# A change to a kernel

A Trainium2 kernel in raw Bass. Each change is traced through the code before it is run; then its result is given, and at the end why.

## The inputs

From the reference program:

~~~python
kernel_name = 'mk_flamingo_gated_d1_seqx_r8_8a0301'
~~~

The reference program's inputs, by name, type and shape:

~~~text
x: float32 [128, 64, 128]
ctx_1024: float32 [128, 64, 128]
g_xattn: float32 [1]
g_ffn: float32 [1]
L0_xattn_W_q: float32 [128, 128]
L0_xattn_b_q: float32 [128]
L0_xattn_W_k: float32 [128, 128]
L0_xattn_b_k: float32 [128]
L0_xattn_W_v: float32 [128, 128]
L0_xattn_b_v: float32 [128]
L0_xattn_W_o: float32 [128, 128]
L0_xattn_b_o: float32 [128]
L0_ffn_w_red: float32 [128, 16]
L0_ffn_wg: float32 [8, 16]
L0_ffn_W1: float32 [8, 128, 256]
L0_ffn_b1: float32 [8, 256]
L0_ffn_W2: float32 [8, 256, 128]
L0_ffn_b2: float32 [8, 128]
~~~

## The kernel

This version passes the check below. Parts that the changes do not touch are left out, as marked.

~~~python
from contextlib import ExitStack
import concourse.bass as bass
from concourse import mybir
ALU = mybir.AluOpType
ACT = mybir.ActivationFunctionType
F32 = mybir.dt.float32
BF16 = mybir.dt.bfloat16
U32 = mybir.dt.uint32
I32 = mybir.dt.int32
AX_X = mybir.AxisListType.X
P = 128
D = 128
H = 16
DK = D // H
S = 64
B = 128
N = B * S
UNIT = P
CU = 4
CT = CU * UNIT
NC_ = N // CT
NU = N // UNIT
GH = 8
G = H // GH
HR = P // GH
CJ = 4
EPS = 1e-5
ISC = float(DK) ** -0.5
NE = 8
GD = 16
HID = 256
HH = HID // P
NT = N // P + NE
RW = D + 4
R_RSTD, R_MEAN, R_GATE, R_ID = D, D + 1, D + 2, D + 3
ROWS = N + P
UA = CU * (NC_ - 4)
NB = 8
def gated_block(nc, x, ctx_in, g_xattn, g_ffn, W_q, b_q, W_k, b_k, W_v, b_v, W_o, b_o, w_red, wg, W1, b1, W2, b2, out):
    es = ExitStack()
    with es:
        def sb(name, shape, dt=F32):
            return es.enter_context(nc.sbuf_tensor(name, shape, dt))
        def pb(name, shape, dt=F32):
            return es.enter_context(nc.psum_tensor(name, shape, dt))
        def sem(name):
            return es.enter_context(nc.semaphore(name))
        x_t = x.rearrange("(t two) s d -> (two s) t d", two=2)
        c_t = ctx_in.rearrange("(t two) s d -> (two s) t d", two=2)
        out_rows = out.rearrange("b s d -> (b s) d")
        records = nc.dram_tensor("records", [NE * ROWS + P, RW], F32, kind="Internal").ap()
        ident = sb("ident", [P, P])
        w16 = sb("w16", [P, 2, G, GH, HR])
        wv = sb("wv", [P, D])
        wo = sb("wo", [P, 2, CJ, D])
        b16 = sb("b16", [P, 2, G])
        hmask = sb("hmask", [P, GH])
        one = sb("one", [1, 1])
        bv = sb("bv", [P, D])
        tgbo = sb("tgbo", [P, D])
        gx = sb("gx", [P, 1])
        tg = sb("tg", [P, 1])
        ksum = sb("ksum", [P, 32])
        mhalf = sb("mhalf", [P, CU])
        tri = sb("tri", [P, P], BF16)
        ones = sb("ones", [P, P], BF16)
        rank = sb("rank", [P, NE])
        ebase = sb("ebase", [P, NE])
        carry = sb("carry", [P, NE])
        oh = sb("oh", [P, NU, NE], BF16)
        blank = sb("blank", [P, RW])
        tgf = sb("tgf", [P, 1])
        gf = sb("gf", [P, 1])
        wred = sb("wred", [P, GD])
        wgs = sb("wgs", [NE, GD])
        wgn = sb("wgn", [NE, GD])
        wgT = sb("wgT", [GD, NE])
        nrm = sb("nrm", [NE, 4])
        wc = sb("wc", [P, NE])
        b1c = sb("b1c", [P, NE, HH])
        eid = sb("eid", [P, NT], I32)
        pos = sb("pos", [P, NU], U32)
        XR = sb("XR", [P, NU, RW])
        X = XR[:, :, 0:D]
        XC = [sb(f"XC{i}", [P, CU, D]) for i in range(2)]
        C = [sb(f"C{i}", [P, CU, D]) for i in range(2)]
        st = sb("st", [P, CU, 6])
        mv = sb("mv", [P, CU, 2])
        ve = sb("ve", [P, CU])
        rstd = sb("rstd", [P, CU])
        gst = sb("gst", [P, CU, 6])
        gmv = sb("gmv", [P, CU, 2])
        gve = sb("gve", [P, CU])
        grstd = sb("grstd", [P, CU])
        wmean = sb("wmean", [GD, 2])
        lg = sb("lg", [P, NU, NE])
        xn = sb("xn", [P, CU, D])
        xT = sb("xT", [P, CT])
        cT = sb("cT", [P, CT])
        Q16 = [sb(f"Q16{i}", [P, G, CT]) for i in range(2)]
# ... lines 101 to 105 left out
        V = [sb(f"V{i}", [P, CU, H, 32]) for i in range(2)]
        mx = sb("mx", [P, CU, G, GH, HR])
        PT = [sb(f"PT{i}", [P, H, S]) for i in range(2)]
        rec = sb("rec", [P, CJ * S])
        OT = [sb(f"OT{i}", [P, CJ, S]) for i in range(2)]
        key, ta, tb = (V[0][:, i].rearrange("p h r -> p (h r)").rearrange("p (u e) -> p u e", e=NE) for i in range(3))
        wq, wk, bo, b1s = (PT[0][:, 2 * i:2 * i + 2, :].rearrange("p h q -> p (h q)") for i in range(4))
        b1s = b1s[0:NE * HH, :]
        token = pos[:, :].bitcast(I32)
        wredT = PT[1][0:GD, 2 * G * P // S:2 * G * P // S + P // S, :].rearrange("p h q -> p (h q)")
        brow = PT[1][0:1, 0:2 * G * P // S, :].rearrange("p h q -> p (h q)").rearrange("p (i g h r) -> p i g h r", i=2, g=G, h=GH)
        wg2 = PT[1][0:NE, H - 1, 0:GD]
        small = PT[0][:, :, :].rearrange("p h q -> p (h q)")
        kd0 = Kd[0][:, :, :, :].rearrange("p g h t -> p (g h t)").bitcast(F32)
        kd1 = Kd[1][:, :, :, :].rearrange("p g h t -> p (g h t)").bitcast(F32)
# ... lines 121 to 123 left out
        at = NE * D
# ... lines 125 to 132 left out
        at = RW * NB
# ... lines 134 to 144 left out
        s1p = [pb(f"s1p{i}", [P, 512]) for i in range(2)]
        pvp = pb("pvp", [P, 512])
        m0 = pb("m0", [P, 512])
        m1 = pb("m1", [P, 512])
# ... lines 149 to 156 left out
        qd_a = sem("qd_a")
        setup_v = sem("setup_v")
        setup_a = sem("setup_a")
        setup_p = sem("setup_p")
        setup_t = sem("setup_t")
        stats = sem("stats")
# ... lines 163 to 184 left out
        pv_ps = sem("pv_ps")
        rec_ok = sem("rec_ok")
        ot_ok = sem("ot_ok")
        o_ps = sem("o_ps")
# ... lines 189 to 231 left out
        NW = 5 + 2 * CJ + 3 + 4
        def steps(eng, step):
            def at(s):
                step(s, s % 2, s < NC_, 1 <= s <= NC_, 2 <= s <= NC_ + 1, s >= 3)
            for s in range(4):
                at(s)
            with eng.Fori(2, NC_ // 2 - 1, 1) as i:
                for p in range(2):
                    step(2 * i + p, p, True, True, True, True)
            for s in range(NC_ - 2, NC_ + 3):
                at(s)
        def settle(eng):
            eng.sem_inc(passed, 1)
        def kd_count(s, p):
            return 256 * ((s + 1) // 2) if isinstance(s, int) else 128 * (s + p)
        def tiles(eng, step):
            for k in range(NB):
                step(k, k, min(k, 2), True)
            with eng.Fori(1, NT // NB, 1) as i:
                for q in range(NB):
                    step(NB * i + q, q, 2, True)
            for k in range(NT, NT + 2):
                step(k, k % NB, 3 if k > NT else 2, False)
        block = es.enter_context(nc.Block())
        @block.sync
        def _(sp):
# ... lines 258 to 261 left out
            for i, b_ in enumerate((b_q, b_k)):
                sp.dma_start(brow[:, i, :, :, 0:DK], b_.rearrange("(o g h d) -> o g h d", o=1, g=G, h=GH)).then_inc(w_in, 16)
            for b in range(2):
                for j in range(CJ):
                    r = 32 * j + HR * b
                    sp.dma_start(wo[r:r + DK, b], W_o.rearrange("(j g d) n -> j d g n", j=CJ, g=4)[j]).then_inc(w_in, 16)
            sp.dma_start(bv[:, :], b_v.rearrange("(o n) -> o n", o=1).to_broadcast([P, D])).then_inc(w_in, 16)
            sp.dma_start(bo[:, :], b_o.rearrange("(o n) -> o n", o=1).to_broadcast([P, D])).then_inc(w_in, 16)
# ... lines 270 to 277 left out
            def step(s, p, proj, peak, attend, gate):
# ... lines 279 to 282 left out
                if proj:
# ... lines 284 to 288 left out
                    for g in range(G):
                        for h in range(GH):
                            r = slice(HR * h, HR * h + DK)
                            sp.dma_start(Kd[p][r, g, h, :], kb[r, g, :]).then_inc(kd_in[p], 16)
                if not isinstance(s, int) or s + 2 < NC_:
# ... lines 294 to 302 left out
                sp.dma_start(w2[:, e], W2.rearrange("e (m p) c -> e p m c", m=HH)[e]).then_inc(we_in, 16)
            sp.dma_start(b2r, b2.rearrange("(o e) c -> o e c", o=1)).then_inc(we_in, 16)
            sp.wait_ge(bpos_ok, 1)
            for e in range(NE):
                r = sp.value_load(bpos[0:1, e:e + 1], min_val=0, max_val=NE * ROWS)
                sp.dma_start(records[bass.ds(r, P), :], blank[:, :]).then_inc(blank_out, 16)
            sp.wait_ge(fill_ok, 16)
            sp.wait_ge(blank_out, 16 * NE)
            sp.wait_ge(rec_out, 16 * NU)
            sp.wait_ge(row_ok, 1)
            def load(i, q):
                if not isinstance(i, int):
                    sp.wait_ge(scat[q], (i - q) * (16 // NB))
                    settle(sp)
                r = sp.value_load(row[0:1, bass.ds(i, 1)], min_val=0, max_val=NE * ROWS)
                sp.dma_start(rr[q], records[bass.ds(r, P), :]).then_inc(r_in[q], 16)
            for q in range(NB):
                load(q, q)
            with sp.Fori(1, NT // NB, 1) as k:
                for q in range(NB):
                    load(NB * k + q, q)
            for q in range(NB):
                sp.wait_ge(scat[q], 16 * (NT // NB))
        @block.gpsimd
        def _(pool):
            nc.gpsimd.memset(brow[:, :, :, :, :], 0.0).then_inc(pool_step, 1)
            nc.gpsimd.memset(one[:, :], 1.0)
            nc.gpsimd.memset(mhalf[:, :], -0.5)
            nc.gpsimd.memset(wo[:, :, :, :], 0.0)
            pool.wait_ge(pool_step, 1)
            nc.gpsimd.memset(brow[:, 1, :, :, DK:DK + 1], 1.0).then_inc(memset_done, 1)
            nc.gpsimd.memset(ident[:, :], 0.0).then_inc(pool_step, 1)
            pool.wait_ge(pool_step, 2)
            nc.gpsimd.affine_select(out=ident[:, :], in_=ident[:, :], compare_op=ALU.not_equal, fill=1.0, base=0,
                                    pattern=[[-1, P]], channel_multiplier=1).then_inc(setup_p, 1)
            nc.gpsimd.memset(V[0][:, :, :, :], 0.0)
            nc.gpsimd.memset(V[1][:, :, :, :], 0.0).then_inc(setup_p, 1)
            nc.gpsimd.memset(mx[:, :, :, :, :], 0.0)
            nc.gpsimd.memset(Kd[0][:, :, :, :].bitcast(U32), 0)
            nc.gpsimd.memset(Kd[1][:, :, :, :].bitcast(U32), 0).then_inc(memset_done, 1)
            nc.gpsimd.memset(hmask[:, :], 1.0).then_inc(hm_ok, 1)
            pool.wait_ge(hm_ok, 1)
            nc.gpsimd.affine_select(out=hmask[:, :], in_=hmask[:, :], compare_op=ALU.is_ge, fill=0.0, base=0,
                                    pattern=[[-HR, GH]], channel_multiplier=1).then_inc(hm_ok, 1)
            pool.wait_ge(hm_ok, 2)
            nc.gpsimd.affine_select(out=hmask[:, :], in_=hmask[:, :], compare_op=ALU.is_ge, fill=0.0, base=HR - 1,
                                    pattern=[[HR, GH]], channel_multiplier=-1).then_inc(hm_ok, 1)
            nc.gpsimd.memset(tri[:, :], 1.0)
            nc.gpsimd.memset(ones[:, :], 1.0)
            nc.gpsimd.memset(blank[:, :], 0.0)
            for e in range(NE):
                nc.gpsimd.memset(rank[:, e:e + 1], float(NE - e))
                nc.gpsimd.memset(ebase[:, e:e + 1], float(ROWS * e))
            nc.gpsimd.iota(token[:, :], pattern=[[P, NU]], base=0, channel_multiplier=1).then_inc(pchain, 1)
            pool.wait_ge(pchain, 1)
            nc.gpsimd.affine_select(out=tri[:, :], in_=tri[:, :], compare_op=ALU.is_gt, fill=0.0, base=0,
                                    pattern=[[1, P]], channel_multiplier=-1)
            nc.gpsimd.tensor_copy(XR[:, :, R_ID].bitcast(I32), token[:, :])
            nc.gpsimd.memset(blank[:, R_ID:R_ID + 1].bitcast(I32), N).then_inc(pchain, 1)
            pool.wait_ge(pchain, 2)
            pool.dma_start(records[NE * ROWS:NE * ROWS + P, :], blank[:, :]).then_inc(fill_ok, 16)
            pool.wait_ge(nrm_ok, 1)
            nc.gpsimd.tensor_tensor(nrm[:, 1:2], nrm[:, 0:1], nrm[:, 3:4], ALU.pow).then_inc(nrm_ok, 1)
            pool.wait_ge(setup_a, 1)
            pool.wait_ge(w_in, 16 * NW)
            nc.gpsimd.tensor_scalar(tgbo[:, :], bo[:, :], tg[:, 0:1], None, ALU.mult).then_inc(pool_step, 1)
            pool.wait_ge(pool_step, 3)
            def norm(c, p):
                pool.wait_ge(stats, c + 1)
                nc.gpsimd.tensor_tensor(rstd[:, :], ve[:, :], mhalf[:, :], ALU.pow).then_inc(rstd_ok, 1)
                pool.wait_ge(rstd_ok, c + 1)
                if not isinstance(c, int) or c >= 1:
                    pool.wait_ge(xT_ps, c)
                settle(pool)
                for u in range(CU):
                    i = nc.gpsimd.tensor_scalar(xn[:, u, :], XC[p][:, u, :],
# ... lines 379 to 385 left out
            def gate_norm(c):
                pool.wait_ge(g_stat, c + 1)
                nc.gpsimd.tensor_tensor(grstd[:, :], gve[:, :], mhalf[:, :], ALU.pow).then_inc(g_rstd, 1)
                pool.wait_ge(g_rstd, c + 1)
                settle(pool)
                nc.gpsimd.tensor_copy(XR[:, bass.ds(CU * c, CU), R_MEAN], gmv[:, :, 0])
                nc.gpsimd.tensor_copy(XR[:, bass.ds(CU * c, CU), R_RSTD], grstd[:, :]).then_inc(g_pay, 1)
            def send(first, last):
                for u in range(first, last):
                    nc.gpsimd.indirect_dma_start(out=records, out_offset=bass.IndirectOffsetOnAxis(ap=pos[:, u:u + 1], axis=0),
                                                 in_=XR[:, u, :], in_offset=None).then_inc(rec_out, 16)
            def step(s, p, proj, peak, attend, gate):
                if gate:
# ... lines 399 to 402 left out
                    pool.wait_ge(x1_ok, CU * (s - 2))
                    settle(pool)
                    nc.gpsimd.tensor_copy(XC[p][:, :, :], X[:, bass.ds(CU * (s - 3), CU), :]).then_inc(g_cp, 1)
                    gate_norm(s - 3)
# ... lines 407 to 422 left out
            def scatter(i, q):
                pool.wait_ge(f_out, i + 1)
                settle(pool)
                nc.gpsimd.indirect_dma_start(
                    out=out_rows, out_offset=bass.IndirectOffsetOnAxis(ap=rr[q][:, R_ID:R_ID + 1].bitcast(U32), axis=0),
                    in_=fo[q], in_offset=None, bounds_check=N - 1, oob_is_err=False).then_inc(scat[q], 16)
            def tstep(k, q, head, tail):
                if head >= 2:
                    scatter(k - 2, (q + NB - 2) % NB)
            tiles(pool, tstep)
        @block.scalar
        def _(act):
# ... lines 435 to 441 left out
            def gate_exp(first, last, k):
                act.wait_ge(diff_ok, k)
                nc.scalar.activation(lg[:, first:last, :], lg[:, first:last, :], ACT.Exp).then_inc(ex_ok, 1)
            def exp(s, u):
                c = s - 2
                for g in range(G):
                    act.wait_ge(s2_ps, 2 * CU * c + 2 * u + g + 1)
                    if u < 2:
                        if not isinstance(s, int) or s >= 3:
                            act.wait_ge(pv_ps, CU * c + u - 1)
                    else:
                        act.wait_ge(pv_ps, CU * c + u - 1)
                    nc.scalar.activation(PT[u % 2][:, GH * g:GH * g + GH, :], s2p[g][:, :].rearrange("p (h q) -> p h q", h=GH),
                                         ACT.Exp).then_inc(pt_ok, 1)
            def step(s, p, proj, peak, attend, gate):
# ... lines 457 to 483 left out
                    if isinstance(s, int) and s == 1:
                        act.wait_ge(hm_ok, 3)
                    act.wait_ge(qm_ok, 2 * s)
                    for h in range(GH):
                        a = nc.scalar.activation(Qd[1 - p][:, 1, h, :], Q16[1 - p][:, 1, :], ACT.Copy, scale=hmask[:, h:h + 1])
                    a.then_inc(qd_a, 1)
                if proj:
                    for g, m in enumerate(s1p):
                        act.wait_ge(q_ps, 2 * s + g + 1)
                        nc.scalar.activation(qb[:, g, :], m[:, :], ACT.Identity, bias=b16[:, 0, g:g + 1],
                                             scale=ISC).then_inc(qb_ok, 1)
                    for g, m in enumerate(s1p):
                        nc.scalar.activation(Q16[p][:, g, :], m[:, :], ACT.Identity, bias=b16[:, 0, g:g + 1],
                                             scale=ISC).then_inc(q_sb, 1)
            steps(act, step)
            gate_exp(UA, NU, 2)
            act.wait_ge(eid_ok, 1)
            act.wait_ge(we_in, 16 * (2 + NE))
            def stage(k, q):
                p = q % 2
                e = act.value_load(eid[0:1, bass.ds(k, 1)], min_val=0, max_val=NE - 1)
                if not isinstance(k, int) or k >= 2:
                    act.wait_ge(f_g, k - 1)
                nc.scalar.activation(w1s[p], w1[:, bass.ds(e, 1), :].rearrange("p o h -> p (o h)"), ACT.Copy)
                nc.scalar.activation(b1t[p], b1c[:, bass.ds(e, 1), :].rearrange("p o m -> p (o m)"), ACT.Copy).then_inc(f_w, 1)
            def tstep(k, q, head, tail):
                if tail:
                    stage(k, q)
                if head >= 1 and (tail or k == NT):
                    i, p = k - 1, 1 - q % 2
                    act.wait_ge(f_h, i + 1)
                    for m in range(HH):
                        a = nc.scalar.activation(fh[p][:, m, :], s1p[p][:, P * m:P * m + P], ACT.Gelu, bias=b1t[p][:, m:m + 1])
                    a.then_inc(f_g, 1)
            tiles(act, tstep)
        @block.vector
        def _(dve):
            nc.vector.memset(ksum[:, :], 0.0).then_inc(setup_v, 1)
            dve.wait_ge(setup_v, 1)
            nc.vector.memset(ksum[0:S, 0:HR], 1.0)
            nc.vector.memset(ksum[S:P, HR:2 * HR], 1.0)
            nc.vector.memset(w16[:, :, :, :, :], 0.0).then_inc(setup_v, 1)
            dve.wait_ge(setup_v, 2)
            dve.wait_ge(w_in, 16 * NW)
            nc.vector.tensor_copy(w16[:, 0, :, :, 0:DK], wq[:, :].rearrange("p (g h d) -> p g h d", g=G, h=GH))
            nc.vector.tensor_copy(w16[:, 1, :, :, 0:DK], wk[:, :].rearrange("p (g h d) -> p g h d", g=G, h=GH)).then_inc(setup_v, 1)
            def stat(c, p):
                dve.wait_ge(x_in[p], 16 * (c // 2) + 16 if isinstance(c, int) else 8 * (c - p) + 16)
                if not isinstance(c, int) or c >= 1:
                    dve.wait_ge(xn_ok, c)
                for u in range(CU):
                    i = nc.vector.bn_stats(st[:, u, :], XC[p][:, u, :])
                i.then_inc(stat_step, 1)
                dve.wait_ge(stat_step, 2 * c + 1)
                settle(dve)
                for u in range(CU):
                    i = nc.vector.bn_aggr(mv[:, u, :], st[:, u, :])
                i.then_inc(stat_step, 1)
                dve.wait_ge(stat_step, 2 * c + 2)
                nc.vector.tensor_scalar_add(ve[:, :], mv[:, :, 1], EPS).then_inc(stats, 1)
            def peak_of(s, u):
                for g in range(G):
                    dve.wait_ge(s1_ps, 2 * CU * (s - 1) + 2 * u + g + 1)
                    if u == 0 and g == 0 and (not isinstance(s, int) or s >= 2):
                        dve.wait_ge(mT_ps, 2 * s - 2)
                    nc.vector.tensor_reduce(mx[:, u, g, :, DK], s1p[g][:, :].rearrange("p (h k) -> p h k", h=GH),
                                            AX_X, ALU.max).then_inc(mx_ok, 1)
            def norm_of(s, u):
                n = CU * (s - 2) + u
                dve.wait_ge(pv_ps, n + 1)
                nc.vector.reciprocal(rec[:, :], pvp[:, CJ * S:2 * CJ * S]).then_inc(rec_ok, 1)
                dve.wait_ge(rec_ok, n + 1)
                if u >= 2 or not isinstance(s, int) or s >= 3:
                    dve.wait_ge(o_ps, n - 1)
                nc.vector.tensor_tensor(OT[u % 2][:, :, :].rearrange("p g q -> p (g q)"), pvp[:, 0:CJ * S], rec[:, :],
                                        ALU.mult).then_inc(ot_ok, 1)
            def x1_of(s, u):
                n = CU * (s - 2) + u
                dve.wait_ge(o_ps, n + 1)
                dve.wait_ge(xb_ok, s - 1)
                xu = X[:, bass.ds(n, 1), :].rearrange("p o d -> p (o d)")
                nc.vector.scalar_tensor_tensor(out=xu, in0=m2[:, 0:D], scalar=tg[:, 0:1], in1=xu,
                                               op0=ALU.mult, op1=ALU.add).then_inc(x1_ok, 1)
            vc = [0]
            def link(i):
                vc[0] += 1
                i.then_inc(chain, 1)
                dve.wait_ge(chain, vc[0])
            nc.vector.memset(nrm[:, 3:4], 0.5)
            link(nc.vector.tensor_tensor(wg2, wgs[:, :], wgs[:, :], ALU.mult))
            nc.vector.tensor_reduce(nrm[:, 0:1], wg2, AX_X, ALU.add).then_inc(nrm_ok, 1)
            dve.wait_ge(nrm_ok, 2)
            link(nc.vector.tensor_scalar_max(nrm[:, 2:3], nrm[:, 1:2], 1e-4))
            link(nc.vector.reciprocal(nrm[:, 0:1], nrm[:, 2:3]))
            nc.vector.tensor_scalar(wgn[:, :], wgs[:, :], nrm[:, 0:1], None, ALU.mult).then_inc(wgn_ok, 1)
            dve.wait_ge(setup_t, 2)
            nc.vector.tensor_copy(b1c[:, :, :].rearrange("p e m -> p (e m)"), s1p[0][:, 0:NE * HH])
            link(nc.vector.tensor_copy(wredT[:, :], m1[0:GD, 0:P]))
            link(nc.vector.tensor_reduce(wmean[:, 0:1], wredT[:, :], AX_X, ALU.add))
            link(nc.vector.tensor_scalar_mul(wmean[:, 1:2], wmean[:, 0:1], 1.0 / D))
            nc.vector.tensor_scalar(wredT[:, :], wredT[:, :], wmean[:, 1:2], None, ALU.subtract).then_inc(wgT_ok, 1)
            dve.wait_ge(setup_t, 3)
            nc.vector.tensor_copy(wgT[:, :], m2[0:GD, 0:NE]).then_inc(wgT_ok, 1)
            dve.wait_ge(setup_t, 4)
            nc.vector.tensor_copy(wc[:, :], pvp[:, 0:NE]).then_inc(wc_ok, 1)
            def gate_stat(c):
                dve.wait_ge(x1_ok, CU * c + CU)
                if not isinstance(c, int) or c >= 1:
                    dve.wait_ge(g_pay, c)
                settle(dve)
                for u in range(CU):
                    i = nc.vector.bn_stats(gst[:, u, :], X[:, bass.ds(CU * c + u, 1), :].rearrange("p o d -> p (o d)"))
                i.then_inc(gs1, 1)
                dve.wait_ge(gs1, 2 * c + 1)
                settle(dve)
                for u in range(CU):
                    i = nc.vector.bn_aggr(gmv[:, u, :], gst[:, u, :])
# ... lines 601 to 603 left out
            def gate_keep(c):
                dve.wait_ge(g_lg, c + 1)
                dve.wait_ge(g_pay, c + 1)
                cu = bass.ds(CU * c, CU)
                nc.vector.tensor_tensor(lg[:, cu, :], pvp[:, 0:CU * NE].rearrange("p (u e) -> p u e", e=NE),
                                        XR[:, cu, R_RSTD:R_RSTD + 1].to_broadcast([P, CU, NE]), ALU.mult).then_inc(g_lgv, 1)
            def route(first, last, k, ky, ta, tb, cols):
# ... lines 611 to 613 left out
                def wide(ap):
                    return ap.rearrange("p (u o) -> p u o", o=1).to_broadcast([P, n, NE])
                def per_expert(ap):
                    return ap.rearrange("p (o e) -> p o e", o=1).to_broadcast([P, n, NE])
# ... lines 618 to 622 left out
                link(nc.vector.tensor_reduce(cols[2], ex, AX_X, ALU.max))
                link(nc.vector.reciprocal(cols[3], cols[1]))
                link(nc.vector.tensor_tensor(cols[4], cols[2], cols[3], ALU.mult))
                dve.wait_ge(setup_a, 4)
# ... lines 627 to 632 left out
                inside, tot = ex, ky
                nc.vector.tensor_copy(inside, pvp[:, 0:n * NE].rearrange("p (u e) -> p u e", e=NE))
                nc.vector.tensor_copy(tot, m2[:, 0:n * NE].rearrange("p (u e) -> p u e", e=NE))
                nc.vector.tensor_copy(ta, m2[:, 0:n * NE].rearrange("p (u e) -> p u e", e=NE)).then_inc(cnt_rd, 1)
# ... lines 637 to 654 left out
            def step(s, p, proj, peak, attend, gate):
                if peak:
                    peak_of(s, 0)
                if gate:
                    gate_stat(s - 3)
                if peak:
                    peak_of(s, 1)
                if isinstance(s, int) and s == NC_ - 1:
                    dve.wait_ge(xb_ok, s)
                    dve.wait_ge(g_tr, s - 3)
                    dve.wait_ge(cT_ps, s)
                    dve.wait_ge(xT_ps, s + 1)
                    m = UA * NE
                    route(0, UA, 1, *[t[:, 0:m].rearrange("p (u e) -> p u e", e=NE) for t in early],
                          [early[i // 2][:, m + UA * (i % 2):m + UA * (i % 2) + UA] for i in range(6)])
                if attend:
                    norm_of(s, 0)
                if peak:
                    peak_of(s, 2)
                if attend:
                    norm_of(s, 1)
                    x1_of(s, 0)
                if peak:
                    peak_of(s, 3)
                if proj and (not isinstance(s, int) or s + 1 < NC_):
                    stat(s + 1, 1 - p)
                if attend:
                    norm_of(s, 2)
                    x1_of(s, 1)
                if peak:
                    for g, m in enumerate(s1p):
                        dve.wait_ge(mT_ps, 2 * (s - 1) + g + 1)
                        nc.vector.tensor_tensor(Q16[1 - p][:, g, :], Q16[1 - p][:, g, :], m[:, :],
                                                ALU.subtract).then_inc(qm_ok, 1)
                if attend:
                    norm_of(s, 3)
                if proj:
                    dve.wait_ge(v_ps, s + 1)
                    if isinstance(s, int) and s < 2:
                        dve.wait_ge(setup_p, 2)
                    for b in range(2):
                        r = slice(S * b, S * b + S)
                        i = nc.vector.tensor_tensor(
                            V[p][r, :, :, HR * b:HR * b + DK],
                            m0[r, :].rearrange("p (u h d) -> p u h d", u=CU, h=H),
                            bv[r, :].rearrange("p (o h d) -> p o h d", o=1, h=H).to_broadcast([S, CU, H, DK]), ALU.add)
                    i.then_inc(v_sb, 1)
                if attend:
                    x1_of(s, 2)
                if peak:
                    dve.wait_ge(qm_ok, 2 * s - 1)
                    if isinstance(s, int) and s == 1:
                        dve.wait_ge(hm_ok, 3)
                    for h in range(GH):
                        i = nc.vector.tensor_scalar(Qd[1 - p][:, 0, h, :], Q16[1 - p][:, 0, :], hmask[:, h:h + 1], None, ALU.mult)
                    i.then_inc(qd_v, 1)
                if attend:
                    x1_of(s, 3)
                if gate:
                    gate_keep(s - 3)
            steps(dve, step)
            wide_col = [small[:, i * NU:i * NU + NU] for i in range(6)]
            total = route(UA, NU, 2, key, ta, tb, wide_col)
            tl = lambda n: small[:, (6 + n) * NU:(6 + n) * NU + NE]
            nc.vector.tensor_tensor(bpos, total, ebase[:, :], ALU.add).then_inc(bpos_ok, 1)
            link(nc.vector.tensor_scalar_add(tl(0).bitcast(I32), total, float(P - 1)))
            link(nc.vector.tensor_single_scalar(tl(1).bitcast(I32), tl(0).bitcast(I32), 7, ALU.arith_shift_right))
            nc.vector.tensor_copy(tl(2), tl(1).bitcast(I32))
            link(nc.vector.tensor_copy(tl(3), tl(1).bitcast(I32)))
            c, d, k = 3, 4, 1
            while k < NE:
                nc.vector.tensor_copy(tl(d)[:, 0:k], tl(c)[:, 0:k])
                link(nc.vector.tensor_tensor(tl(d)[:, k:NE], tl(c)[:, k:NE], tl(c)[:, 0:NE - k], ALU.add))
                c, d, k = d, c, 2 * k
            link(nc.vector.tensor_scalar(tl(5), tl(2), float(-P), float(ROWS), ALU.mult, ALU.add))
            dve.wait_ge(tile_ok, 2)
            link(nc.vector.tensor_tensor(
                cmpt, tl(c).rearrange("p (o e) -> p o e", o=1).to_broadcast([P, NT, NE]),
# ... lines 733 to 743 left out
            def ft_norm(i, q):
                p = q % 2
                if isinstance(i, int):
                    dve.wait_ge(r_in[q], 16 * (i // NB) + 16)
                else:
                    dve.wait_ge(r_in[q], (i - q) * (16 // NB) + 16)
                nc.vector.tensor_scalar(fx[p], rr[q][:, 0:D], rr[q][:, R_MEAN:R_MEAN + 1], rr[q][:, R_RSTD:R_RSTD + 1],
                                        ALU.subtract, ALU.mult).then_inc(f_xn, 1)
            def ft_copy(i, q):
                p = q % 2
                dve.wait_ge(f_tr, i + 1)
                nc.vector.tensor_copy(fxT[p], s2p[p][:, 0:P]).then_inc(f_xT, 1)
            def ft_out(i, q):
                p = q % 2
                dve.wait_ge(f_o, i + 1)
                if not isinstance(i, int) or i >= NB:
                    dve.wait_ge(scat[q], (i - q) * (16 // NB))
                nc.vector.scalar_tensor_tensor(out=fo[q], in0=(m0, m1)[p][:, 0:D], scalar=rr[q][:, R_GATE:R_GATE + 1],
                                               in1=rr[q][:, 0:D], op0=ALU.mult, op1=ALU.add).then_inc(f_out, 1)
            ft_norm(0, 0)
            for k in range(NB):
                ft_norm(k + 1, (k + 1) % NB)
                ft_copy(k, k)
                if k >= 2:
                    ft_out(k - 2, k - 2)
            with dve.Fori(1, NT // NB - 1, 1) as i:
                for q in range(NB):
                    ft_norm(NB * i + q + 1, (q + 1) % NB)
                    ft_copy(NB * i + q, q)
                    ft_out(NB * i + q - 2, (q + NB - 2) % NB)
            for k in range(NT - NB, NT + 2):
                if k + 1 < NT:
                    ft_norm(k + 1, (k + 1) % NB)
                if k < NT:
                    ft_copy(k, k % NB)
                ft_out(k - 2, (k - 2) % NB)
        @block.tensor
        def _(pe):
            pe.wait_ge(setup_p, 1)
            pe.wait_ge(w_in, 16 * NW)
            for g in range(2 * G):
                i = nc.tensor.matmul(m0[:, g:g + 1], brow[0:1, g // G, g % G].rearrange("p h r -> p (h r)"), one[0:1, 0:1],
                                     start=(g == 0), stop=True, skip_group_check=True)
            i.then_inc(setup_t, 1)
            nc.tensor.transpose(s1p[0][:, 0:NE * HH], b1s[:, :], ident[0:NE * HH, 0:NE * HH])
            nc.tensor.transpose(m1[0:GD, 0:P], wred[:, :], ident[:, :]).then_inc(setup_t, 1)
            pe.wait_ge(wgn_ok, 1)
            nc.tensor.transpose(m2[0:GD, 0:NE], wgn[:, :], ident[0:NE, 0:NE]).then_inc(setup_t, 1)
            pe.wait_ge(wgT_ok, 2)
            nc.tensor.matmul(pvp[:, 0:NE], wredT[:, :], wgT[:, :], start=True, stop=True).then_inc(setup_t, 1)
            pe.wait_ge(wc_ok, 1)
            pe.wait_ge(setup_a, 3)
            pe.wait_ge(setup_v, 3)
            def scores2(s, u, p):
                for g in range(G):
                    n = 2 * CU * (s - 2) + 2 * u + g
                    if u or not isinstance(s, int) or s >= 3:
                        pe.wait_ge(pt_ok, n - 1)
                    if u == 0:
                        pe.wait_ge(qd_a if g else qd_v, s - 1)
                    for b in range(2):
                        t = slice(UNIT * u + S * b, UNIT * u + S * b + S)
                        i = nc.tensor.matmul(s2p[g][S * b:S * b + S, :].rearrange("p (h q) -> p h q", h=GH),
                                             kT[p][:, g, t], Qd[p][:, g, :, t], start=True, stop=True)
                    i.then_inc(s2_ps, 1)
            def scores1(s, u, p):
                for g in range(G):
                    n = 2 * CU * (s - 1) + 2 * u + g
                    if u or not isinstance(s, int) or s >= 2:
                        pe.wait_ge(mx_ok, n - 1)
                    for b in range(2):
                        t = slice(UNIT * u + S * b, UNIT * u + S * b + S)
                        i = nc.tensor.matmul(s1p[g][S * b:S * b + S, :].rearrange("p (h q) -> p h q", h=GH),
                                             qb[:, g, t], Kd[p][:, g, :, t], start=True, stop=True)
                    i.then_inc(s1_ps, 1)
            def values(s, u, p):
                n = CU * (s - 2) + u
                pe.wait_ge(pt_ok, 2 * n + 2)
                if u == 0:
                    pe.wait_ge(v_sb, s - 1)
                    if not isinstance(s, int) or s >= 4:
                        pe.wait_ge(g_lgv, s - 3)
                if u or not isinstance(s, int) or s >= 3:
                    pe.wait_ge(ot_ok, n)
                for j in range(CJ):
                    nc.tensor.matmul(pvp[32 * j:32 * j + 32, CJ * S:2 * CJ * S], ksum[:, :],
                                     PT[u % 2][:, 4 * j:4 * j + 4, :].rearrange("p h q -> p (h q)"),
                                     start=True, stop=False, skip_group_check=True)
                for g in range(4):
                    for j in range(CJ):
                        i = nc.tensor.matmul(pvp[32 * j:32 * j + 32, S * g:S * g + S], V[p][:, u, 4 * j + g, :],
                                             PT[u % 2][:, 4 * j + g, :], start=False, stop=(g == 3), skip_group_check=True)
                i.then_inc(pv_ps, 1)
            def project_out(s, u):
                n = CU * (s - 2) + u
                pe.wait_ge(ot_ok, n + 1)
                if u or not isinstance(s, int) or s > 2:
                    pe.wait_ge(x1_ok, n)
                for g in range(4):
                    for b in range(2):
                        i = nc.tensor.matmul(m2[S * b:S * b + S, 0:D], OT[u % 2][:, g, :], wo[:, b, g, :],
                                             start=(g == 0), stop=(g == 3), skip_group_check=True)
                i.then_inc(o_ps, 1)
            def count(first, last, k):
                pe.wait_ge(oh_ok, k)
                o = oh[:, first:last, :].rearrange("p u e -> p (u e)")
                nc.tensor.matmul(pvp[:, 0:(last - first) * NE], tri[:, :], o, start=True, stop=True).then_inc(cnt_ps, 1)
                nc.tensor.matmul(m2[:, 0:(last - first) * NE], ones[:, :], o, start=True, stop=True).then_inc(cnt_ps, 1)
            def step(s, p, proj, peak, attend, gate):
                if proj:
                    pe.wait_ge(xn_ok, s + 1)
                    if not isinstance(s, int) or s >= 1:
                        pe.wait_ge(v_sb, s)
                    for u in range(CU):
                        i = nc.tensor.transpose(m0[:, UNIT * u:UNIT * u + UNIT], xn[:, u, :], ident[:, :])
                    i.then_inc(xT_ps, 1)
                    pe.wait_ge(c_in[p], 16 * (s // 2) + 16 if isinstance(s, int) else 8 * (s - p) + 16)
                    for u in range(CU):
                        i = nc.tensor.transpose(m1[:, UNIT * u:UNIT * u + UNIT], C[p][:, u, :], ident[:, :])
                    i.then_inc(cT_ps, 1)
                if peak:
                    pe.wait_ge(qb_ok, 2 * s)
                    pe.wait_ge(q_sb, 2 * s)
                    pe.wait_ge(kd_in[1 - p], kd_count(s, p))
                    scores1(s, 0, 1 - p)
                if attend:
                    scores2(s, 0, p)
                if peak:
                    scores1(s, 1, 1 - p)
                if proj:
                    pe.wait_ge(xT_sb, s + 1)
                    pe.wait_ge(cT_sb, s + 1)
                    for g, m in enumerate((m0, m1)):
                        nc.tensor.matmul(m[:, :], w16[:, 1, g].rearrange("p h r -> p (h r)"), cT[:, :], start=True,
                                         stop=True).then_inc(k_ps, 1)
                if attend:
                    scores2(s, 1, p)
# ... lines 881 to 897 left out
                if proj:
                    pe.wait_ge(k_sb, 2 * s + 2)
                    for u in range(CU):
                        i = nc.tensor.matmul(m0[:, D * u:D * u + D], cT[:, UNIT * u:UNIT * u + UNIT], wv[:, :],
                                             start=(u == 0), stop=(u == CU - 1), skip_group_check=True)
                    i.then_inc(v_ps, 1)
                if gate:
                    pe.wait_ge(g_cp, s - 2)
                    for u in range(CU):
                        i = nc.tensor.transpose(m1[:, UNIT * u:UNIT * u + UNIT], XC[p][:, u, :], ident[:, :])
                    i.then_inc(g_tr, 1)
                if attend:
                    project_out(s, 1)
                if peak:
                    pe.wait_ge(mx_ok, 2 * CU * s)
                    for g, m in enumerate(s1p):
                        for u in range(CU):
                            i = nc.tensor.transpose(m[:, UNIT * u:UNIT * u + UNIT],
                                                    mx[:, u, g].rearrange("p h r -> p (h r)"), ident[:, :])
                        i.then_inc(mT_ps, 1)
                if attend:
                    values(s, 3, p)
                if proj:
                    for g, m in enumerate(s1p):
                        if peak:
                            pe.wait_ge(qm_ok, 2 * (s - 1) + g + 1)
                        nc.tensor.matmul(m[:, :], w16[:, 0, g].rearrange("p h r -> p (h r)"), xT[:, :], start=True,
                                         stop=True).then_inc(q_ps, 1)
                if attend:
                    project_out(s, 2)
                    project_out(s, 3)
                if gate:
# ... lines 930 to 934 left out
                    for u in range(CU):
                        i = nc.tensor.matmul(pvp[:, NE * u:NE * u + NE], cT[:, UNIT * u:UNIT * u + UNIT], wc[:, :],
                                             start=True, stop=True, skip_group_check=True)
                    i.then_inc(g_lg, 1)
            steps(pe, step)
# ... lines 940 to 942 left out
            def tstep(k, q, head, tail):
                p = q % 2
                if tail:
                    pe.wait_ge(f_xn, k + 1)
                    nc.tensor.transpose(s2p[p][:, 0:P], fx[p], ident[:, :]).then_inc(f_tr, 1)
                if head >= 1 and (tail or k == NT):
                    i, r = k - 1, 1 - p
                    pe.wait_ge(f_xT, i + 1)
                    pe.wait_ge(f_w, i + 1)
                    for m in range(HH):
                        j = nc.tensor.matmul(s1p[r][:, P * m:P * m + P], w1s[r][:, P * m:P * m + P], fxT[r],
                                             start=(m == 0), stop=(m == HH - 1), skip_group_check=True)
                    j.then_inc(f_h, 1)
                if head >= 2:
# ... lines 957 to 961 left out
                    for m in range(HH):
                        j = nc.tensor.matmul((m0, m1)[p][:, 0:D], fh[p][:, m, :],
                                             w2[:, bass.ds(e, 1), m, :].rearrange("p o c -> p (o c)"),
                                             start=(m == 0), stop=False)
                    nc.tensor.matmul((m0, m1)[p][:, 0:D], ones_row, b2r[:, bass.ds(e, 1), :].rearrange("p o c -> p (o c)"),
                                     start=False, stop=True).then_inc(f_o, 1)
            tiles(pe, tstep)
_INS = ["x", "ctx_1024", "g_xattn", "g_ffn", "L0_xattn_W_q", "L0_xattn_b_q", "L0_xattn_W_k", "L0_xattn_b_k",
        "L0_xattn_W_v", "L0_xattn_b_v", "L0_xattn_W_o", "L0_xattn_b_o", "L0_ffn_w_red", "L0_ffn_wg",
        "L0_ffn_W1", "L0_ffn_b1", "L0_ffn_W2", "L0_ffn_b2"]
def kernel(**inputs):
# ... lines 973 to 975 left out
    from concourse.bass_utils import run_bass_kernel_spmd as _run
    nc = _bacc.Bacc("TRN2", target_bir_lowering=False, num_devices=1)
    arrays, args = {}, []
    for name in _INS:
        a = _np.ascontiguousarray(inputs[name])
        arrays[f"in_{name}"] = a
        args.append(nc.dram_tensor(f"in_{name}", a.shape, _mybir.dt.from_np(a.dtype), kind="ExternalInput").ap())
    args.append(nc.dram_tensor("out_0", (B, S, D), F32, kind="ExternalOutput").ap())
# ... lines 984 to 987 left out
~~~

## The check

Each version is built for the chip and then run in the instruction-level simulator with its race detector on. The run must end, and the outputs must be finite and agree with the reference within bounds. A version can fail by a data race, a semaphore race, a deadlock, NaN or inf, wrong values, a read of memory that it has not written, or a refusal by the build. The simulator fills memory that was never written with NaN and refuses most reads of bytes that still belong to an earlier tile.

## Change 1, to the kernel above

~~~diff
--- before.py
+++ after.py
@@ -60,7 +60,6 @@
         tgbo = sb("tgbo", [P, D])
         gx = sb("gx", [P, 1])
         tg = sb("tg", [P, 1])
-        ksum = sb("ksum", [P, 32])
         mhalf = sb("mhalf", [P, CU])
         tri = sb("tri", [P, P], BF16)
         ones = sb("ones", [P, P], BF16)
@@ -518,12 +517,8 @@
             tiles(act, tstep)
         @block.vector
         def _(dve):
-            nc.vector.memset(ksum[:, :], 0.0).then_inc(setup_v, 1)
+            nc.vector.memset(w16[:, :, :, :, :], 0.0).then_inc(setup_v, 1)
             dve.wait_ge(setup_v, 1)
-            nc.vector.memset(ksum[0:S, 0:HR], 1.0)
-            nc.vector.memset(ksum[S:P, HR:2 * HR], 1.0)
-            nc.vector.memset(w16[:, :, :, :, :], 0.0).then_inc(setup_v, 1)
-            dve.wait_ge(setup_v, 2)
             dve.wait_ge(w_in, 16 * NW)
             nc.vector.tensor_copy(w16[:, 0, :, :, 0:DK], wq[:, :].rearrange("p (g h d) -> p g h d", g=G, h=GH))
             nc.vector.tensor_copy(w16[:, 1, :, :, 0:DK], wk[:, :].rearrange("p (g h d) -> p g h d", g=G, h=GH)).then_inc(setup_v, 1)
@@ -551,8 +546,11 @@
             def norm_of(s, u):
                 n = CU * (s - 2) + u
                 dve.wait_ge(pv_ps, n + 1)
-                nc.vector.reciprocal(rec[:, :], pvp[:, CJ * S:2 * CJ * S]).then_inc(rec_ok, 1)
-                dve.wait_ge(rec_ok, n + 1)
+                settle(dve)
+                nc.vector.stream_shuffle(rec[:, :], pvp[:, 0:CJ * S], [r | DK for r in range(32)]).then_inc(rec_ok, 1)
+                dve.wait_ge(rec_ok, 2 * n + 1)
+                nc.vector.reciprocal(rec[:, :], rec[:, :]).then_inc(rec_ok, 1)
+                dve.wait_ge(rec_ok, 2 * n + 2)
                 if u >= 2 or not isinstance(s, int) or s >= 3:
                     dve.wait_ge(o_ps, n - 1)
                 nc.vector.tensor_tensor(OT[u % 2][:, :, :].rearrange("p g q -> p (g q)"), pvp[:, 0:CJ * S], rec[:, :],
@@ -692,6 +690,8 @@
                     dve.wait_ge(v_ps, s + 1)
                     if isinstance(s, int) and s < 2:
                         dve.wait_ge(setup_p, 2)
+                        for b in range(2):
+                            nc.vector.memset(V[p][S * b:S * b + S, :, :, HR * b + DK:HR * b + HR], 1.0)
                     for b in range(2):
                         r = slice(S * b, S * b + S)
                         i = nc.vector.tensor_tensor(
@@ -793,7 +793,7 @@
             nc.tensor.matmul(pvp[:, 0:NE], wredT[:, :], wgT[:, :], start=True, stop=True).then_inc(setup_t, 1)
             pe.wait_ge(wc_ok, 1)
             pe.wait_ge(setup_a, 3)
-            pe.wait_ge(setup_v, 3)
+            pe.wait_ge(setup_v, 2)
             def scores2(s, u, p):
                 for g in range(G):
                     n = 2 * CU * (s - 2) + 2 * u + g
@@ -825,14 +825,10 @@
                         pe.wait_ge(g_lgv, s - 3)
                 if u or not isinstance(s, int) or s >= 3:
                     pe.wait_ge(ot_ok, n)
-                for j in range(CJ):
-                    nc.tensor.matmul(pvp[32 * j:32 * j + 32, CJ * S:2 * CJ * S], ksum[:, :],
-                                     PT[u % 2][:, 4 * j:4 * j + 4, :].rearrange("p h q -> p (h q)"),
-                                     start=True, stop=False, skip_group_check=True)
                 for g in range(4):
                     for j in range(CJ):
                         i = nc.tensor.matmul(pvp[32 * j:32 * j + 32, S * g:S * g + S], V[p][:, u, 4 * j + g, :],
-                                             PT[u % 2][:, 4 * j + g, :], start=False, stop=(g == 3), skip_group_check=True)
+                                             PT[u % 2][:, 4 * j + g, :], start=(g == 0), stop=(g == 3), skip_group_check=True)
                 i.then_inc(pv_ps, 1)
             def project_out(s, u):
                 n = CU * (s - 2) + u
~~~

### Trace

1. The diff, hunk by hunk.
- Hunk 1 removes the SBUF tensor `ksum` [128, 32].
- Hunk 2 removes three `ksum` memsets, one `setup_v` increment and `wait_ge(setup_v, 2)`.
- Hunk 3, `norm_of`: adds `settle(dve)` (`passed`), a `stream_shuffle` from `pvp[:, 0:256]` into `rec`, and an in-place reciprocal; `rec_ok` counts two per call.
- Hunk 4: for s = 0, 1 VectorE sets `V[p]` rows 0:64 columns 8:16 and rows 64:128 columns 24:32 to 1.0.
- Hunk 5: TensorE waits for `setup_v` 2, not 3.
- Hunk 6, `values`: removes the four `ksum` matmuls into `pvp[:, 256:512]`; the value matmuls take `start=(g == 0)`.

2. `setup_v`. The `w16` memset increments to 1, `dve.wait_ge(setup_v, 1)` precedes the copies, and the second copy increments to 2. `pe.wait_ge(setup_v, 2)` is met by that copy alone, so `w16` is complete. The removed wait guarded the `w16` memset, which the wait on 1 now guards. The printed uses of `ksum` are all removed. Lines 435 to 441 and 457 to 483 are left out; no printed line has another wait on `setup_v`.

3. The ones in `V`. Constants: DK = 8, HR = 16, S = 64, CJ = 4, CU = 4, NC_ = 16. GpSimd zeroes `V[0]` and `V[1]`, the second raising `setup_p` to 2; the new memsets follow `dve.wait_ge(setup_p, 2)`. `proj` holds at s = 0 and 1 with p = 0 and 1, both Python integers, so both buffers are filled. The memsets start at partitions 0 and 64. Do they overlap their neighbours? The following `tensor_tensor` writes columns 0:8 (b = 0) and 16:24 (b = 1), disjoint from 8:16 and 24:32. TensorE reads `V[p]` after `pe.wait_ge(v_sb, s - 1)`; the increment sits on the last `tensor_tensor`, behind the memsets. The Trainium skill (PSUM — Partial Sum Buffer) states that the VectorE queue is strict FIFO and that an increment attached to an engine instruction fires at its completion. At s = 2, p = 0, `v_sb` 1 comes from step 0; at s = 3, p = 1, `v_sb` 2 comes from step 1. The memsets lie ahead of those increments in the queue.

4. Do the ones survive? `key, ta, tb` alias `V[0]`, and are used only in `route(UA, NU, 2, ...)` after `steps(dve, step)`. The last `values` on `V[0]` is at s = 16, and `norm_of(16, 3)` has waited for `pv_ps` 60 before that. The early route uses `early`, defined in left-out lines. Zeros in `V` were already needed through step 17.

5. The matmul result. Output row r of quadrant j, columns 64g:64g+64, is the sum over 128 partitions of `V[p][:, u, 4j+g, r]` times `PT[:, 4j+g, :]`. Rows 0:8 are values of batch 0, rows 8:16 the sum over keys 0:64, rows 16:24 values of batch 1, rows 24:32 the sum over keys 64:128. The old `ksum` gave rows 0:16 the first sum and rows 16:32 the second, for the same head order 4j+g along the columns.

6. Accumulate flags. The loop is g outer, j inner. At g = 0 each of j = 0..3 has `start=True` and writes partitions 32j:32j+32, columns 0:64. By the same skill page, a first matmul clears the written-bits of the whole bank on the quadrants it writes, and a later matmul overwrites where the bit is clear. So g = 0 clears each quadrant once; g = 1, 2, 3 write columns 64:128, 128:192, 192:256 with bits clear and overwrite. No column is written twice, so stale gate logits in `pvp[:, 0:32]` or counts in columns 0:256 are replaced. Columns 256:512 are no longer read by `norm_of`.

7. Waits in `values`. The removed block held no wait. `pt_ok`, `v_sb`, `g_lgv` and `ot_ok` remain ahead of the first matmul. Can the next `values` write `pvp` while the shuffle reads it? `pe.wait_ge(ot_ok, n)` is met by the `tensor_tensor` of call n − 1, which follows `rec_ok` 2n, hence both the shuffle and the reciprocal. The bank is free by then.

8. `rec_ok` by hand, n = 4(s − 2) + u, in call order u = 0..3.
- s = 2, u = 0: n = 0, shuffle to 1, wait 1, reciprocal to 2, wait 2.
- s = 2, u = 1: waits 3 and 4.
- s = 9, u = 2: n = 30, waits 61 and 62.
- s = 17, u = 3: n = 63, waits 127 and 128.
Each increment is waited on before the next is issued, so no wait has two possible sources. No other printed line uses `rec_ok`.

9. Does the shuffle overwrite `rec` while the previous `tensor_tensor` still reads it? The shuffle follows `dve.wait_ge(pv_ps, n + 1)`. That increment comes from `values` n, which waited for `ot_ok` n, the completion of that reader. For n = 0 no earlier reader exists. The shuffle writes all 128 × 256 elements before the reciprocal reads them.

10. The mask. `r | 8` maps 0..7 to 8..15, keeps 8..15, maps 16..23 to 24..31, keeps 24..31. All 32 entries lie within 0..31. Read as the source row of output row r, each row receives the sum of its own batch, as `ksum` gave. The many-to-one form only makes sense in that reading; the Trainium skill does not give the mask's direction. Legality: the Trainium skill (VectorE: DVE Perf Modes) lists STREAM_SHUFFLE with a PSUM operand at 1× and describes a 32-way permute. One PSUM input, fp32 on both sides, both starting at partition 0. The Trainium skill (GPSIMD Engine Reference) warns that free any-quadrant routing needs at most 32 active partitions; here input and output share quadrants, so no crossing is asked for.

11. Values of `OT`. Rows 8:16 and 24:32 were 0 and are now sum × 1/sum = 1. Do they reach the output? `wo` is zeroed whole, and the DMAs fill `wo[r:r + DK, b]` with r = 32j + 16b only. Rows 8:16 and 24:32 of each quadrant stay zero, so 1 × 0 adds nothing. The sums are those inverted before, of exponentials with the maximum subtracted, and stay finite.

12. `settle(dve)` adds a sequencer increment of `passed`. No printed line waits on `passed`, so the extra 64 increments meet nothing there; it carries no completion claim, since `pv_ps` does the ordering. SBUF use falls by 128 bytes per partition.

13. Weighing. No fault follows from the printed lines: counts on `setup_v` and `rec_ok` agree, the flags overwrite correctly, and the new ones are cancelled by zero rows of `wo`. The riskiest new access is the shuffle's read of `pvp[:, 0:256]`, closed by `dve.wait_ge(pv_ps, n + 1)` before it and `pe.wait_ge(ot_ok, n)` after it. Next is TensorE's read of the memset ones, closed by `pe.wait_ge(v_sb, s - 1)`. The residual risk is a build refusal of a 128-partition shuffle out of PSUM. The version is expected to pass.

Verdict before the run: it passes the check (chance of passing: 77 in 100).

### Result

The version passed the check.

## Why change 1 passed

A near version failed with a data race:

~~~text
RaceCondition: Serialization hazard (Pool instruction with Q7 core 0 writing SBUF partitions 64-79 then Pool instruction with Q7 core 4 writing SBUF partitions 64-79): the earlier instruction is Pool instruction #18 and engine Pool is only synchronized with Pool instructions through #14 when the current instruction issues; two Q7 cores both reading, or both writing, the same 16 SBUF partitions at the same time can corrupt data and hang the Pool engine (seen on trn2 hardware). Make the Pool engine wait for the earlier instruction's completion before it issues the current one.
Earlier instruction:
[cut]
~~~

From that version to this one:

~~~diff
--- before.py
+++ after.py
@@ -337,9 +337,4 @@
             nc.gpsimd.memset(V[0][:, :, :, :], 0.0)
             nc.gpsimd.memset(V[1][:, :, :, :], 0.0).then_inc(setup_p, 1)
-            pool.wait_ge(setup_p, 2)
-            for v in V:
-                for b in range(2):
-                    i = nc.gpsimd.memset(v[S * b:S * b + S, :, :, HR * b + DK:HR * b + HR], 1.0)
-            i.then_inc(setup_p, 1)
             nc.gpsimd.memset(mx[:, :, :, :, :], 0.0)
             nc.gpsimd.memset(Kd[0][:, :, :, :].bitcast(U32), 0)
@@ -552,4 +547,5 @@
                 n = CU * (s - 2) + u
                 dve.wait_ge(pv_ps, n + 1)
+                settle(dve)
                 nc.vector.stream_shuffle(rec[:, :], pvp[:, 0:CJ * S], [r | DK for r in range(32)]).then_inc(rec_ok, 1)
                 dve.wait_ge(rec_ok, 2 * n + 1)
@@ -694,5 +690,7 @@
                     dve.wait_ge(v_ps, s + 1)
                     if isinstance(s, int) and s < 2:
-                        dve.wait_ge(setup_p, 3)
+                        dve.wait_ge(setup_p, 2)
+                        for b in range(2):
+                            nc.vector.memset(V[p][S * b:S * b + S, :, :, HR * b + DK:HR * b + HR], 1.0)
                     for b in range(2):
                         r = slice(S * b, S * b + S)
~~~

The most delicate new write was the block of ones in `V`. It now stands on VectorE: `nc.vector.memset(V[p][S * b:S * b + S, :, :, HR * b + DK:HR * b + HR], 1.0)`, after `dve.wait_ge(setup_p, 2)`, which orders it behind GpSimd's zeroing. TensorE reads it only after `pe.wait_ge(v_sb, s - 1)`.

The near version issued these memsets on GpSimd. The rule comes from the message: two Q7 cores writing the same 16 partitions need a completion wait between the instructions. Cores count from the operand's start partition, so the b = 1 memset (start 64) gives partitions 64-79 to core 0, while an instruction starting at partition 0 gives them to core 4. The later instruction is likely `nc.gpsimd.memset(mx[:, :, :, :, :], 0.0)`, issued with no wait; #14 is likely the `V[1]` zeroing covered by `pool.wait_ge(setup_p, 2)`, and #18 the last of the four memsets. The tensors differ; the partitions are shared. The hazard is real on trn2.

The `mx` memset also stands in the passing kernel, where the `V` memsets before it start at partition 0 too, so each core keeps its partitions. The chip: not run.

The trace in hindsight. Step 3 decided it: the ones are written on VectorE behind `setup_p` 2 and read behind `v_sb`; steps 6, 7, 9 and 11 closed the flags, `pvp`, `rec` and `wo`. The trace did not say why the engine matters for a memset starting at partition 64. Steps 2, 4 and 12 rested partly on left-out lines (further `setup_v` waits, `early`, `passed`), and step 10 inferred the mask's direction. The result settles, for the build and the simulator only, that the 128-partition shuffle out of PSUM is accepted and that the mask routes the sums as read.

To carry over. When a change adds GpSimd instructions whose operand starts at a partition other than 0, check the other GpSimd instructions, on any tensor, for a different core that also writes, or also reads, the same 16 partitions without a completion wait or an explicit drain between them.
